# A change to a kernel

A Trainium2 kernel in Tile for eight cores. Each change is traced through the code before it is run; then its result is given, and at the end why.

## The inputs

From the reference program:

~~~python
kernel_name = 'mk_xattn_seq_d1_seqx_r2_4d67ff'
~~~

The reference program's inputs, by name, type and shape, before any split over the cores:

~~~text
x: bfloat16 [8, 224, 512]
ctx_1024: bfloat16 [8, 750, 512]
L0_xattn_Wq: bfloat16 [512, 512]
L0_xattn_bq: bfloat16 [512]
L0_xattn_Wk: bfloat16 [512, 512]
L0_xattn_bk: bfloat16 [512]
L0_xattn_Wv: bfloat16 [512, 512]
L0_xattn_bv: bfloat16 [512]
L0_xattn_Wo: bfloat16 [512, 512]
L0_xattn_bo: bfloat16 [512]
L0_xattn_gamma: bfloat16 [512]
L0_xattn_beta: bfloat16 [512]
~~~

## The kernel

This version passes the check below.

~~~python
import numpy as np
from concourse import mybir
import concourse.bass as bass
from concourse.replica_groups import get_dma_mask_from_physical, logical_to_physical_core_id
from concourse.libnrt import PhysicalAddress
BF = mybir.dt.bfloat16
F32 = mybir.dt.float32
ACT = mybir.ActivationFunctionType
ALU = mybir.AluOpType
B8 = ("core_a", "core_b", "hbm")
def input_shard_spec():
    return {"x": (B8, None, None), "ctx_1024": (B8, None, None)}
def kernel(tc, ins, outs):
    nc = tc.nc
    x, ctx = ins["x"], ins["ctx_1024"]
    out = outs[0]
    Wq, Wk, Wv, Wo = (ins["L0_xattn_W" + n] for n in "qkvo")
    bq, bk, bv, bo = (ins["L0_xattn_b" + n] for n in "qkvo")
    gamma, beta = ins["L0_xattn_gamma"], ins["L0_xattn_beta"]
    H, D, NK, KT = 16, 32, 750, 6
    QO, QN = (0, 126), (126, 98)
    OVER = KT * 128 - NK
    PIECES = tuple(
        (ch, rows, slice(256 * f, 256 * f + 256))
        for ch, n in enumerate(QN)
        for f in range(2)
        for rows in (slice(0, n // 2), slice(n // 2, n))
    )
    ZMAX = 1e18
    MK = 4
    SLOT = 2304
    SCALE = 1.0 / float(np.sqrt(np.float32(D)))
    with (
        tc.tile_pool(name="sb", bufs=1) as sb,
        tc.tile_pool(name="work", bufs=2) as wk,
        tc.tile_pool(name="psS", bufs=3, space=bass.MemoryType.PSUM) as psS,
        tc.tile_pool(name="psP", bufs=2, space=bass.MemoryType.PSUM) as psP,
    ):
        c2 = ctx[:, :, :].rearrange("b s d -> (b s) d")
        x2 = x[:, :, :].rearrange("b s d -> (b s) d")
        cT = sb.tile([128, 4, KT * 128], BF, name="cT")
        xT = sb.tile([128, 4, 224], BF, name="xT")
        WT = {n: sb.tile([128, 4, 512], BF, name="WT" + n) for n in "qkvo"}
        xin = sb.tile([128, 2, 512], BF, name="xin")
        w0 = {n: sb.tile([128, 512], BF, name="w0" + n) for n in "qk"}
        brow = sb.tile([8, 128], BF, name="brow")
        for i, bb in enumerate((bq, bk)):
            nc.gpsimd.dma_start(out=brow[4 * i : 4 * i + 4, :], in_=bb[:].rearrange("(t p) -> t p", p=128))
        nc.sync.dma_start(out=w0["k"][:], in_=Wk[0:128, :])
        nc.scalar.dma_start(out=xin[0 : QN[0], 0, :], in_=x2[0 : QN[0], :])
        nc.scalar.dma_start(out=w0["q"][:], in_=Wq[0:128, :])
        nc.scalar.dma_start(out=xin[0 : QN[1], 1, :], in_=x2[QO[1] : 224, :])
        for i, lo in enumerate((0, 256, NK - 256)):
            nc.sync.dma_start_transpose(out=cT[:, :, 256 * i : 256 * i + 256], in_=c2[lo : lo + 256, :])
        nc.sync.dma_start_transpose(out=WT["k"][:, :, 128:512], in_=Wk[128:512, :])
        nc.sync.dma_start_transpose(out=WT["q"][:, :, 128:512], in_=Wq[128:512, :])
        nc.sync.dma_start_transpose(out=WT["v"][:], in_=Wv[:, :])
        bvb = sb.tile([128, 512], BF, name="bvb")
        gab = sb.tile([128, 512], BF, name="gab")
        beb = sb.tile([128, 512], BF, name="beb")
        nc.sync.dma_start(out=bvb[:], in_=bv[:].partition_broadcast(128))
        nc.sync.dma_start_transpose(out=WT["o"][:], in_=Wo[:, :])
        nc.sync.dma_start(out=gab[:], in_=gamma[:].partition_broadcast(128))
        nc.sync.dma_start(out=beb[:], in_=beta[:].partition_broadcast(128))
        nc.scalar.preload_act_table_set("natural_log_exp_and_others")
        warm = sb.tile([128, 512], BF, name="warm")
        nc.vector.memset(warm[:], 0.0)
        ident = sb.tile([128, 128], BF, name="ident")
        nc.gpsimd.memset(ident[:], 0.0)
        nc.gpsimd.affine_select(
            out=ident[:], in_=ident[:], compare_op=ALU.not_equal, fill=1.0, base=0,
            pattern=[[-1, 128]], channel_multiplier=1,
        )
        idb = [sb.tile([n + 1, n], BF, name=f"idb{n}") for n in QN]
        for t, n in zip(idb, QN):
            nc.gpsimd.affine_select(
                out=t[:], in_=ident[0 : n + 1, 0:n], compare_op=ALU.not_equal, fill=1.0, base=-n,
                pattern=[[0, n]], channel_multiplier=1,
            )
        for a in range(2):
            nc.gpsimd.dma_start(out=xin[QN[a] : QN[a] + 1, a, :], in_=bo[:].unsqueeze(0))
        ones = sb.tile([128, 2, 32], BF, name="ones")
        nc.vector.memset(ones[:], 1.0)
        nc.vector.memset(ones[0:OVER, 1, :], 0.0)
        keep = sb.tile([128, 1], F32, name="keep")
        nc.vector.memset(keep[:], 1.0)
        nc.vector.memset(keep[0:OVER, :], 0.0)
        bvk = sb.tile([128, 512], BF, name="bvk")
        every = [sb.tile([n, 8, 512], BF, name=f"every{c}") for c, n in enumerate(QN)]
        redone = [sb.tile([n, 8, 512], BF, name=f"redone{c}") for c, n in enumerate(QN)]
        Va = sb.tile([128, KT, 512], BF, name="Va")
        P = sb.tile([128, 4 * KT, 4, 224], BF, name="P")
        KTt = sb.tile([128, 4, KT * 128], BF, name="KTt")
        AGAIN = slice(MK * 128, MK * 128 + OVER)
        nc.gpsimd.memset(KTt[:, :, AGAIN], 0.0)
        QT = sb.tile([128, 4, 224], BF, name="QT")
        bias = sb.tile([128, 8], F32, name="bias")
        epst = sb.tile([128, 1], F32, name="epst")
        nc.vector.memset(epst[:], 1e-5)
        L = sb.tile([128, 4, 224], F32, name="L")
        cs = sb.tile([128, 6], F32, name="cs")
        okc = sb.tile([128, 6], BF, name="okc")
        fl = sb.tile([16, 1], mybir.dt.int32, name="fl")
        flags = sb.tile([16, 8, 1], mybir.dt.int32, name="flags")
        anyf = sb.tile([1, 8], mybir.dt.int32, name="anyf")
        OT = sb.tile([128, 4, 224], BF, name="OT")
        wps = psS.tile([128, 2, 512], F32, name="S")
        def warm_up(k):
            for _ in range(k):
                nc.tensor.matmul(wps[:, 0, :], warm[:, 0:128], warm[:], start=True, stop=True)
        def t_x(a):
            n = QN[a]
            ps = psS.tile([128, 4, 512], BF, name="S")[:, :, 0:128]
            for c in range(4):
                nc.tensor.transpose(ps[:, c, 0:n], xin[0:n, a, c * 128 : (c + 1) * 128], ident[0:n, 0:n])
            (nc.vector.tensor_copy if a else nc.scalar.copy)(xT[:, :, QO[a] : QO[a] + n], ps[:, :, 0:n])
        def t_w0(n):
            ps = psS.tile([128, 4, 512], BF, name="S")[:, :, 0:128]
            for c in range(4):
                nc.tensor.transpose(ps[:, c, :], w0[n][:, c * 128 : (c + 1) * 128], ident[:])
            (nc.vector.tensor_copy if n == "k" else nc.scalar.copy)(WT[n][:, :, 0:128], ps[:])
        def t_bias():
            ps = psP.tile([128, 16], BF, name="mm")
            nc.tensor.transpose(ps[:, 0:8], brow[:], ident[0:8, 0:8])
            nc.vector.tensor_copy(bias[:], ps[:, 0:8])
        def q_proj(m):
            ps = psP.tile([128, 224], F32, name="mm")
            for c in range(4):
                nc.tensor.matmul(
                    ps[:], WT["q"][:, c, m * 128 : (m + 1) * 128], xT[:, c, :], start=(c == 0), stop=(c == 3)
                )
                yield 224
            if m == 0:
                nc.scalar.activation(QT[:, m, :], ps[:], ACT.Identity, bias=bias[:, m : m + 1])
            else:
                nc.vector.tensor_scalar(QT[:, m, :], ps[:], bias[:, m : m + 1], None, ALU.add)
        def k_proj(m, lo, n):
            parts = [(max(lo, a), min(lo + n, b)) for a, b in ((0, AGAIN.start), (AGAIN.stop, KT * 128))]
            parts = [slice(a, b) for a, b in parts if a < b]
            ps = psP.tile([128, n], F32, name="mm")
            for p in parts:
                to = ps[:, p.start - lo : p.stop - lo]
                for c in range(4):
                    nc.tensor.matmul(
                        to, WT["k"][:, c, m * 128 : (m + 1) * 128], cT[:, c, p], start=(c == 0), stop=(c == 3)
                    )
                    yield p.stop - p.start
            for p in parts:
                to = ps[:, p.start - lo : p.stop - lo]
                nc.vector.tensor_scalar(KTt[:, m, p], to, bias[:, 4 + m : 5 + m], None, ALU.add)
        def v_proj(kt):
            ps = psP.tile([128, 512], F32, name="mm")
            for c in range(4):
                nc.tensor.matmul(
                    ps[:], cT[:, c, kt * 128 : (kt + 1) * 128], WT["v"][:, c, :], start=(c == 0), stop=(c == 3)
                )
                yield 512
            if kt == MK:
                nc.vector.scalar_tensor_tensor(Va[:, kt, :], ps[:], keep[:], bvk[:], ALU.mult, ALU.add)
            else:
                nc.vector.tensor_tensor(Va[:, kt, :], ps[:], bvb[:], ALU.add)
        def s_unit(lo, hi, o=0, n=224):
            k = hi - lo
            ps = [psS.tile([128, 2, 512], F32, name="S") for _ in range(2)]
            for i in range(lo, hi):
                m, kt = divmod(i, KT)
                for j in range(4):
                    r = slice(32 * j, 32 * j + 32)
                    nc.tensor.matmul(
                        ps[j // 2][:, j % 2, (i - lo) * n : (i - lo + 1) * n],
                        KTt[r, m, kt * 128 : (kt + 1) * 128],
                        QT[r, m, o : o + n],
                        start=True,
                        stop=True,
                    )
            for h in range(2):
                yield
                nc.scalar.activation(
                    P[:, lo:hi, 2 * h : 2 * h + 2, o : o + n].rearrange("p i j q -> p j i q"),
                    ps[h][:, :, 0 : k * n].rearrange("p j (i q) -> p j i q", q=n),
                    ACT.Exp,
                    scale=SCALE,
                )
        def pv(ms, ch, pool=psP):
            n, o, k = QN[ch], QO[ch], len(ms)
            qs = slice(o, o + n)
            if pool is psP:
                acc = psP.tile([128, k, 2, n], F32, name="mm")
            else:
                acc = psS.tile([128, 2, 512], F32, name="S")[:, 0:k, 0 : 2 * n].rearrange("p m (z q) -> p m z q", z=2)
            passes = [
                (m, z, kt)
                for m in ms
                for z, kts in ((0, range(KT - 2)), (1, [*z_terms(m, ch), MK]))
                for kt in kts
            ]
            passes += [(m, 0, kt) for m in ms for kt in range(KT - 2, KT)]
            for i, (m, z, kt) in enumerate(passes):
                for j in range(4):
                    h = 4 * m + j
                    nc.tensor.matmul(
                        acc[32 * j : 32 * j + 32, m - ms[0], z, :],
                        ones[:, int(kt is MK), :] if z else Va[:, kt, 32 * h : 32 * h + 32],
                        (P[:, m * KT + kt] if isinstance(kt, int) else kt)[:, j, qs],
                        start=(i == 0),
                        stop=(kt is MK or (z == 0 and kt == KT - 1)),
                        skip_group_check=True,
                    )
                yield n
            mm = slice(ms[0], ms[0] + k)
            R = wk.tile([128, k, 128], F32, name=f"R{k}")
            nc.scalar.activation(L[:, mm, qs], acc[:, :, 1, :], ACT.Ln)
            yield 0
            nc.scalar.activation(
                R[:, 0:k, 0:n], L[:, mm, qs], ACT.Exp, scale=-1.0,
                accum_out=cs[:, 2 + ms[-1] : 3 + ms[-1]] if ch and ms[-1] != 2 else None,
            )
            yield 0
            nc.vector.tensor_tensor(OT[:, mm, qs], acc[:, :, 0, :], R[:, 0:k, 0:n], ALU.mult)
        Zs, Zb = [[sb.tile([128, 4, 224], BF, name=f"z{n}{m}") for m in range(4)] for n in "sb"]
        def z_terms(m, ch):
            if ch == 0 or m < 2:
                return [Zs[m]]
            return [Zs[2], Zb[2]] if m == 2 else [Zb[3], Zs[3], 5]
        def add(eng, z, m, a, b, qs, js=slice(0, 4)):
            p = [P[:, m * KT + t, js, qs] if isinstance(t, int) else t[:, js, qs] for t in (a, b)]
            eng.tensor_tensor(z[:, js, qs], p[0], p[1], ALU.add)
        def z_sum(U):
            V, G = nc.vector, nc.gpsimd
            if U < 8:
                for m in range(2):
                    k = U - 3 * m
                    if k == 2:
                        add(V, Zs[m], m, 0, 1, slice(0, 224))
                        add(G, Zb[m], m, 2, 3, slice(0, 224))
                    elif k == 3:
                        add(G, Zb[m], m, Zb[m], 5, slice(0, 224))
                    elif k == 4:
                        add(V, Zs[m], m, Zs[m], Zb[m], slice(0, 224))
            for ch in range(2):
                k, qs = U - 6 - 3 * ch, slice(QO[ch], QO[ch] + QN[ch])
                if k == 1:
                    add(V, Zs[2], 2, 0, 1, qs)
                    add(G, Zb[2], 2, 2, 3, qs)
                elif k == 2:
                    add(G, Zb[3], 3, 0, 1, qs)
                    add(G, Zb[2], 2, Zb[2], 5, qs)
                elif k == 3 and ch == 0:
                    add(V, Zs[2], 2, Zs[2], Zb[2], qs)
                    add(V, Zs[3], 3, 2, 3, qs)
                    add(G, Zb[3], 3, Zb[3], 5, qs)
                elif k == 4 and ch == 0:
                    add(V, Zs[3], 3, Zs[3], Zb[3], qs)
        zs = {}
        ys = [sb.tile([n, 512], BF, name=f"y{c}") for c, n in enumerate(QN)]
        def out_proj(ch, ms, fs=(0, 1), first=False, last=False):
            n, o = QN[ch], QO[ch]
            for f in fs:
                c = slice(256 * f, 256 * f + 256)
                if first:
                    zs[ch, f] = psP.tile([128, 256], F32, name="mm")[0:n]
                    nc.tensor.matmul(zs[ch, f], idb[ch][:], xin[0 : n + 1, ch, c], start=True, stop=False)
                    yield 256
                for m in ms:
                    nc.tensor.matmul(
                        zs[ch, f], OT[:, m, o : o + n], WT["o"][:, m, c], start=False, stop=(last and m == ms[-1])
                    )
                    yield 256
        def check_sum(col, ch, sign, ms=slice(0, 4)):
            z = L[:, ms, QO[ch] : QO[ch] + QN[ch]]
            junk = wk.tile([128, 4, 128], BF, name="junk")
            nc.scalar.activation(
                junk[:, 0 : z.shape[1], 0 : QN[ch]], z, ACT.Exp, scale=sign, accum_out=cs[:, col : col + 1]
            )
        def flag():
            nc.vector.tensor_scalar(okc[:], cs[:], ZMAX, None, ALU.is_le)
            count = psS.tile([128, 2, 512], F32, name="S")[0:16, 0, 0:1]
            for i in range(6):
                nc.tensor.matmul(count, ones[:, 0, 0:16], okc[:, i : i + 1], start=(i == 0), stop=(i == 5))
            yield
            nc.vector.tensor_scalar(fl[:], count, 128.0 * 6, None, ALU.is_lt)
        class Norm:
            def __init__(self, ch):
                self.ch, self.n = ch, QN[ch]
                shapes = {"st": [128, 2, 6], "mv": [128, 2], "rs": [128, 1], "t": [128, 512]}
                self.st, self.mv, self.rs, self.t = [wk.tile(v, F32, name=k)[0 : self.n] for k, v in shapes.items()]
            def stats(self):
                for f in range(2):
                    nc.vector.bn_stats(self.st[:, f], zs[self.ch, f])
                nc.vector.bn_aggr(self.mv, self.st)
            def center(self, f):
                c = slice(256 * f, 256 * f + 256)
                nc.vector.scalar_tensor_tensor(
                    self.t[:, c], zs[self.ch, f], self.mv[:, 0:1], gab[0 : self.n, c], ALU.subtract, ALU.mult
                )
            def ln(self):
                nc.scalar.activation(self.rs, self.mv[:, 1:2], ACT.Ln, bias=epst[0 : self.n])
            def exp(self):
                nc.scalar.activation(self.rs, self.rs, ACT.Exp, scale=-0.5)
            def y(self, f):
                c = slice(256 * f, 256 * f + 256)
                nc.vector.scalar_tensor_tensor(
                    ys[self.ch][:, c], self.t[:, c], self.rs, beb[0 : self.n, c], ALU.mult, ALU.add
                )
        E = mybir.EngineType
        def run(g):
            for _ in g:
                pass
        def chain(*gs):
            for g in gs:
                yield from g
        def fill(g, budget):
            while budget > 0:
                c = next(g, None)
                if c is None:
                    return
                budget -= c
        with tc.manual_schedule(engines={E.PE, E.Activation, E.DVE, E.Pool}):
            warm_up(6)
            t_w0("k")
            t_x(0)
            t_bias()
            warm_up(1)
            t_w0("q")
            t_x(1)
            run(k_proj(0, 0, 256))
            run(q_proj(0))
            run(k_proj(0, 256, 256))
            order = [k_proj(0, 512, 256), k_proj(1, 0, 384), k_proj(1, 384, 384), q_proj(1)]
            order += [k_proj(2, 0, 384), q_proj(2), k_proj(2, 384, 384), k_proj(3, 0, 384), q_proj(3)]
            order += [k_proj(3, 384, 384)] + [v_proj(kt) for kt in range(KT)]
            g = chain(*order)
            units = [(2 * i, 2 * i + 2, 0, 224) for i in range(6)]
            units += [(lo, lo + 4, QO[c], QN[c]) for c in range(2) for lo in (12, 16, 20)]
            for U, unit in enumerate(units):
                if U == len(units) - 1:
                    break
                run(s_unit(*unit))
                fill(g, {0: 2488, 1: 2360, 2: 2432, 3: 2232, 4: 1664}.get(U, SLOT))
                z_sum(U)
                if U == 3:
                    nc.gpsimd.tensor_copy(bvk[:], bvb[:])
                    nc.gpsimd.memset(bvk[0:OVER, :], 0.0)
                if U == 8:
                    nc.gpsimd.memset(flags[:], 0)
                    for e in every:
                        nc.gpsimd.memset(e[:, 0, 0:2], 0.0)
            run(g)
            n0, n1 = QN
            z_sum(U)
            run(pv((0, 1), 0))
            g2, g3 = pv((2,), 0), pv((3,), 0, psS)
            fill(g2, 8 * n0)
            fill(g3, 8 * n0)
            run(g2)
            run(g3)
            run(s_unit(*unit))
            add(nc.gpsimd, Zs[3], 3, 2, 3, slice(QO[1], 224))
            check_sum(0, 0, 1.0)
            for f in range(2):
                run(out_proj(0, [0, 1], (f,), first=True))
            for f in range(2):
                run(out_proj(0, [2, 3], (f,), last=True))
            g, g2, g3 = pv((0, 1), 1, psS), pv((2,), 1, psS), pv((3,), 1, psS)
            fill(g, 16 * n1)
            fill(g2, 9 * n1)
            fill(g3, 10 * n1)
            norm = Norm(0)
            norm.stats()
            norm.center(0)
            norm.center(1)
            norm.ln()
            next(g)
            norm.exp()
            next(g)
            norm.y(0)
            run(g)
            next(g2), next(g3), next(g2), next(g3)
            run(g2)
            run(g3)
            norm.y(1)
            run(out_proj(1, [], first=True))
            run(out_proj(1, [0, 1], (0,)))
            run(out_proj(1, [0], (1,)))
            run(out_proj(1, [2, 3], (0,), last=True))
            run(out_proj(1, [1, 2, 3], (1,), last=True))
            check_sum(2, 1, 1.0)
            check_sum(1, 0, -1.0)
            check_sum(4, 1, -1.0, slice(2, 3))
            norm, verdict = Norm(1), flag()
            norm.stats()
            next(verdict)
            norm.ln()
            norm.exp()
            norm.center(0)
            run(verdict)
            norm.y(0)
            norm.center(1)
            norm.y(1)
        def softmax_with_max():
            nc.vector.tensor_copy(KTt[:, :, AGAIN], KTt[:, :, AGAIN.start - OVER : AGAIN.start])
            for ch in range(2):
                n, o = QN[ch], QO[ch]
                for m in range(4):
                    acc = psP.tile([128, 128], F32, name="mm")
                    for j in range(4):
                        h = 4 * m + j
                        r = slice(32 * j, 32 * j + 32)
                        s = psS.tile([128, 2, 512], F32, name="S")
                        for hf in range(2):
                            nc.tensor.matmul(
                                s[0:n, hf, 0:384], QT[r, m, o : o + n], KTt[r, m, 384 * hf : 384 * hf + 384],
                                start=True, stop=True,
                            )
                        p = wk.tile([128, KT, 128], BF, name="slowp")
                        pt = wk.tile([128, KT, 128], BF, name="slowpt")
                        mx = wk.tile([128, 2], F32, name="slowm")
                        nc.vector.reduce_max(mx[0:n, 0:1], s[0:n, :, 0:384], axis=mybir.AxisListType.XY)
                        nc.vector.tensor_scalar(mx[0:n, 0:1], mx[0:n, 0:1], -SCALE, None, ALU.mult)
                        pf = p[0:n].rearrange("q t k -> q (t k)")
                        nc.scalar.activation(
                            pf.rearrange("q (f k) -> q f k", f=2), s[0:n, :, 0:384], ACT.Exp, bias=mx[0:n, 0:1], scale=SCALE
                        )
                        nc.vector.memset(p[0:n, MK, 0:OVER], 0.0)
                        nc.vector.reduce_sum(mx[0:n, 1:2], pf, axis=mybir.AxisListType.X)
                        nc.vector.reciprocal(mx[0:n, 1:2], mx[0:n, 1:2])
                        nc.vector.tensor_scalar(pf, pf, mx[0:n, 1:2], None, ALU.mult)
                        tp = psS.tile([128, KT, 128], BF, name="S")
                        for kt in range(KT):
                            nc.tensor.transpose(tp[:, kt, 0:n], p[0:n, kt, :], ident[0:n, 0:n])
                        nc.vector.tensor_copy(pt[:, :, 0:n], tp[:, :, 0:n])
                        for kt in range(KT):
                            nc.tensor.matmul(
                                acc[r, 0:n], Va[:, kt, 32 * h : 32 * h + 32], pt[:, kt, 0:n],
                                start=(kt == 0), stop=(kt == KT - 1),
                            )
                    nc.vector.tensor_copy(OT[:, m, o : o + n], acc[:, 0:n])
                run(out_proj(ch, [0, 1, 2, 3], first=True, last=True))
                norm = Norm(ch)
                norm.stats()
                norm.ln()
                norm.exp()
                for f in range(2):
                    norm.center(f)
                    norm.y(f)
        groups = [list(range(8))]
        NP = len(PIECES)
        with (
            tc.collective(
                replica_groups=groups, shared_outs=[e[:] for e in every + redone] + [flags[:]], sems=NP + 8
            ) as cc,
            tc.manual_schedule(engines={E.SP}),
        ):
            FLAGS, REDONE = cc.sems[NP], [None, *cc.sems[NP + 1 :]]
            def arms(engines):
                for arm in tc.SwitchCoreId(engines, n=128):
                    base = arm.logical - arm.logical % 8
                    yield arm.logical % 8, [logical_to_physical_core_id(base + r) for r in range(8)]
            def mask(rank, phys):
                return get_dma_mask_from_physical(phys[rank], phys[0])
            def send(dst, src, sem, rank, phys):
                to = PhysicalAddress.from_phys(phys[0])
                cc.remote_dma(
                    dst, src, remote_sem=sem, pid=to.pnc, routing_id=to.rid, dma_engine_mask=mask(rank, phys)
                )
            def send_piece(i, rank, phys):
                ch, rows, cols = PIECES[i]
                send(every[ch][rows, rank, cols], ys[ch][rows, cols], cc.sems[i], rank, phys)
            def own_rows(eng, ch, c=slice(0, 512)):
                eng.dma_start(out=out[0, QO[ch] : QO[ch] + QN[ch], c], in_=ys[ch][:, c])
            def receive(sem, into, phys):
                cc.wait_inc(sem, sum(mask(r, phys).bit_count() for r in range(1, 8)), acquire=[into])
            def receive_piece(i, phys):
                ch, rows, cols = PIECES[i]
                receive(cc.sems[i], every[ch][rows, :, cols], phys)
                to = slice(QO[ch] + rows.start, QO[ch] + rows.stop)
                nc.sync.dma_start(out=out[1:8, to, cols].rearrange("r p f -> p r f"), in_=every[ch][rows, 1:8, cols])
            def load(v, engines):
                return nc.values_load(v, engines=engines, min_val=0, max_val=7)
            for rank, phys in arms([E.Pool, E.SP]):
                if rank == 0:
                    cc.wait_entry_barrier(synchronizes=[e[:] for e in every + redone] + [flags[:]])
                    for i in range(NP):
                        if i == NP // 2:
                            own_rows(nc.sync, 1)
                            receive(FLAGS, flags[:], phys)
                        elif i in (0, 2):
                            own_rows(nc.sync, 0, PIECES[i][2])
                        receive_piece(i, phys)
                    for k in (4, 2, 1):
                        src = flags[0:1, :, 0] if k == 4 else anyf
                        nc.gpsimd.tensor_tensor(anyf[:, 0:k], src[:, 0:k], src[:, k : 2 * k], ALU.add)
                    with tc.If(load(anyf[0:1, 0:1], (E.Pool,)) != 0):
                        slow = [load(flags[0:1, r, 0:1], (E.Pool,)) for r in range(8)]
                        for r in range(1, 8):
                            with tc.If(slow[r] != 0):
                                cc.wait_inc(
                                    REDONE[r], 2 * mask(r, phys).bit_count(), acquire=[e[:, r] for e in redone]
                                )
                                for ch in range(2):
                                    nc.gpsimd.dma_start(
                                        out=out[r, QO[ch] : QO[ch] + QN[ch], :], in_=redone[ch][:, r, :]
                                    )
                else:
                    for i in range(NP):
                        if i == NP // 2:
                            send(flags[:, rank], fl[:], FLAGS, rank, phys)
                        send_piece(i, rank, phys)
            with tc.If(load(fl[0:1, 0:1], (E.PE, E.Activation, E.DVE, E.Pool)) != 0):
                softmax_with_max()
                for rank, phys in arms([E.Pool]):
                    for ch in range(2):
                        if rank == 0:
                            own_rows(nc.gpsimd, ch)
                        else:
                            send(redone[ch][:, rank], ys[ch][:], REDONE[rank], rank, phys)
~~~

## The check

Each version is built for the chip and then run in the instruction-level simulator with its race detector on. The run must end, and the outputs must be finite and agree with the reference within bounds. A version can fail by a data race, a semaphore race, a deadlock, NaN or inf, wrong values, a read of memory that it has not written, or a refusal by the build. The simulator fills memory that was never written with NaN and refuses most reads of bytes that still belong to an earlier tile. Tile gives a tile its slot at its first write; tiles of one tag take their slots in the order in which the code first writes them, while other ready work may be reordered; a deadlock over slots is found when the kernel is built. The race detector takes semaphore waits and drains, with what follows from them, as order. Queue order serves between TensorE's matmuls and transposes, except in the row-tile case below; on another engine it does not order a compute instruction's write after an earlier compute instruction's read, whatever the distance. It also counts as data races, when nothing orders them, two engines on one PSUM bank and 32-partition quadrant, reads included; two matmuls from different row tiles of one tiling mode into one bank and quadrant; and two Pool instructions in which different Q7 cores both read or both write the same 16 partitions, the cores being counted from each operand's start partition. A wait on an engine's compute instruction covers its earlier compute instructions. Most reads of SBUF or PSUM bytes last written under another tensor's name are refused, padding included.

## Change 1, to the kernel above

~~~diff
--- before.py
+++ after.py
@@ -181,13 +181,13 @@
                     ACT.Exp,
                     scale=SCALE,
                 )
-        def pv(ms, ch, pool=psP):
+        def pv(ms, ch, into=None):
             n, o, k = QN[ch], QO[ch], len(ms)
             qs = slice(o, o + n)
-            if pool is psP:
+            if into is None:
                 acc = psP.tile([128, k, 2, n], F32, name="mm")
             else:
-                acc = psS.tile([128, 2, 512], F32, name="S")[:, 0:k, 0 : 2 * n].rearrange("p m (z q) -> p m z q", z=2)
+                acc = into[:, 0:k, 0 : 2 * n].rearrange("p m (z q) -> p m z q", z=2)
             passes = [
                 (m, z, kt)
                 for m in ms
@@ -221,7 +221,7 @@
         def z_terms(m, ch):
             if ch == 0 or m < 2:
                 return [Zs[m]]
-            return [Zs[2], Zb[2]] if m == 2 else [Zb[3], Zs[3], 5]
+            return [Zs[2], Zb[2]] if m == 2 else [2, 3, 5, Zb[3]]
         def add(eng, z, m, a, b, qs, js=slice(0, 4)):
             p = [P[:, m * KT + t, js, qs] if isinstance(t, int) else t[:, js, qs] for t in (a, b)]
             eng.tensor_tensor(z[:, js, qs], p[0], p[1], ALU.add)
@@ -349,22 +349,24 @@
             n0, n1 = QN
             z_sum(U)
             run(pv((0, 1), 0))
-            g2, g3 = pv((2,), 0), pv((3,), 0, psS)
+            banks = psS.tile([128, 2, 512], F32, name="S")
+            g2, g3 = pv((2,), 0, banks[:, 0:1]), pv((3,), 0, banks[:, 1:2])
             fill(g2, 8 * n0)
             fill(g3, 8 * n0)
             run(g2)
             run(g3)
             run(s_unit(*unit))
-            add(nc.gpsimd, Zs[3], 3, 2, 3, slice(QO[1], 224))
             check_sum(0, 0, 1.0)
             for f in range(2):
                 run(out_proj(0, [0, 1], (f,), first=True))
             for f in range(2):
                 run(out_proj(0, [2, 3], (f,), last=True))
-            g, g2, g3 = pv((0, 1), 1, psS), pv((2,), 1, psS), pv((3,), 1, psS)
+            g, g2, g3 = (
+                pv(ms, 1, psS.tile([128, 2, 512], F32, name="S")) for ms in ((0, 1), (2,), (3,))
+            )
             fill(g, 16 * n1)
             fill(g2, 9 * n1)
-            fill(g3, 10 * n1)
+            fill(g3, 11 * n1)
             norm = Norm(0)
             norm.stats()
             norm.center(0)
~~~

### Trace

1. The hunks, in order.
   - `pv(ms, ch, into=None)`: the pool argument becomes a target. With none, `acc` is a `psP` "mm" tile; otherwise it is a view `into[:, 0:k, 0 : 2 * n]` of PSUM that the caller owns.
   - `z_terms`: for `ch == 1`, `m == 3` the list goes from `[Zb[3], Zs[3], 5]` to `[2, 3, 5, Zb[3]]`.
   - Tail, chunk 0: `banks`, one "S" tile of two banks, holds both `g2` and `g3`. `g2` leaves `psP`, and `g3` no longer has its own "S" tile.
   - The Pool `add` into `Zs[3]` over columns 126..223 is removed.
   - Tail, chunk 1: the three "S" tiles are made in a generator expression and handed to `pv`; the fill for `g3` goes from `10 * n1` to `11 * n1`.

2. Shapes of the views. `banks[:, 0:1]` is [128, 1, 512], and with k = 1, n = 126 the slice `[:, 0:1, 0:252]` splits into z = 2, q = 126. That is 1008 bytes from the start of the first bank. `banks[:, 1:2]` starts 2048 bytes further on, at the next bank. Chunk 1 gives k = 2 or 1 with 2n = 196, inside 512. Every matmul output `acc[32 * j : 32 * j + 32, m - ms[0], z, :]` stays in one bank: m - ms[0] is 0 for the single-m calls and 0 or 1 for `(0, 1)`. The shapes hold. No call still passes a pool: `pv((0, 1), 0)` takes the default.

3. Does one group's clear reach the other in the shared tile? `start=(i == 0)` is set on the first pass for each j, so on each of the four quadrants. The Trainium skill's PSUM page says such a matmul clears the bits of the whole 2 KiB bank containing its output, on the quadrants written, and only that bank. `g2` clears bank 0 of `banks` and `g3` bank 1. `fill(g2, 8 * n0)` is followed by `fill(g3, 8 * n0)`, so `g3`'s clear comes while `g2` is finished but unread; it touches neither `g2`'s bits nor its data. Inside one bank, z = 0 uses columns 0..125 and z = 1 columns 126..251. The first z = 1 pass finds clear bits and overwrites, and later ones add.

4. Pass counts against the fills. Chunk 0, m = 2: z = 0 over kt 0..3 is 4, z = 1 over `[Zs[2], MK]` is 2, and kt 4, 5 add 2, total 8. For m = 3 `ch == 0` returns `[Zs[3]]`, again 8. Chunk 1, `(0, 1)`: 2 × (4 + 2) + 2 × 2 = 16. m = 2: 4 + 3 + 2 = 9. m = 3: 4 + 5 + 2 = 11, matching the new `11 * n1`. So each fill stops at the yield after the last matmul. The interleaved `next(g)` and `next(g2), next(g3)` calls then step through Ln and Exp as intended.

5. Is the denominator for m = 3, chunk 1 still complete? The passes are kt = 2, 3, 5, `Zb[3]`, 4. `Zb[3]` in columns 126..223 is P0 + P1: for U = 11, ch = 1, k = 11 - 6 - 3 = 2, and `add(G, Zb[3], 3, 0, 1, qs)` runs. The step that adds tile 5 to `Zb[3]` is guarded by `k == 3 and ch == 0`, so it does not run for chunk 1 and tile 5 is not counted twice. All six terms appear once. `int(kt is MK)` is 1 only for 4, so the mask `ones[:, 1, :]` goes to tile 4 alone. The integers 2, 3, 5 select `P[:, 18 + kt]`, bf16 and [128, 98] after `[:, j, qs]`. Dropping one bf16 rounding changes the values only slightly, toward exactness.

6. Who writes those P entries before the read? Unit 11 is (20, 24, 126, 98), so it writes P 20..23, that is m = 3, t = 2..5, in exactly the columns read. `run(s_unit(*unit))` comes before the chunk 1 passes, and the ordering of PE behind ACT is Tile's. P 18 and 19 come from unit 10, before the `z_sum(U)` that forms `Zb[3]`. Closed by `run(s_unit(*unit))`.

7. Does anything still read the removed half of `Zs[3]`? For m = 3, chunk 1 no longer lists it. Chunk 0 reads only columns 0..125, written by the `k == 3` and `k == 4` branches at U = 9 and 10. `z_sum` also writes only `qs` of chunk 0. So no unwritten bytes are read. The lost Pool instruction also gave PE a wait on Pool. PE now needs `Zb[2]` and `Zb[3]`, both written in `z_sum(11)`, and Tile derives those waits from the accesses themselves.

8. Slots of "S", three of them. Unit 10 has two tiles, freed after its exps; `banks` takes one slot; unit 11 takes two. Then `g`, `g2`, `g3` of chunk 1 need three. Could a PE write wait for a release that lies behind it? `banks` is released by the OT product of `g3`, issued by `run(g3)` before `run(s_unit(*unit))`. That product needs the eight passes of `g3`, earlier on PE, and Ln and Exp on ACT, behind only unit 10's exps and earlier `pv` work. Unit 11's exps come next on ACT, and need only unit 11's matmuls. All these precede the chunk 1 passes on their queues. The verdict's `count` tile comes after the three are consumed. No cycle.

9. The eager `psS.tile` calls: three tiles exist before the first of them is written. Slots go at first write, and the first writes come as g, g2, g3, the order of the fills. The call order therefore takes nothing early.

10. Slots of "mm", two. `pv((0, 1), 0)` takes one, and `zs[0, 0]`, `zs[0, 1]` follow with `g2` out of the way. The second needs at most the release of `pv((0, 1), 0)` after its OT product, already issued on DVE. `zs[0, 0]` stays alive until `norm.center(0)`, `zs[0, 1]` until `norm.center(1)`. The chunk 1 `pv` calls use "S", so nothing asks for a third "mm" slot before then; `out_proj(1, ...)` comes after `norm.center(1)`.

11. PSUM collisions. While PE writes bank 1 of `banks` for `g3`, an overlap with a read of bank 0 would be on another bank, which the skill's PSUM page says runs clean. ACT's Ln and DVE's product on the same bank are a chain through L and R. The passes of `pv` use 128 rows, so one row tile writes each bank; unit 11's row tiles keep a bank each through `ps[j // 2][:, j % 2, ...]`. When slots pass between the two uses, the release waits on the readers, which themselves wait on the matmuls.

12. Other users. `check_sum`, `flag` and the accumulator columns `cs[:, 5:6]` for `(3,)` and `cs[:, 3:4]` for `(0, 1)` are unchanged, since `pv` still uses `ms[-1]`. The slow path uses its own tiles. Total PSUM stays at 3 × 2 + 2 × 1 = 8 banks.

13. Weighing. No fault was found. The riskiest new access is the pair of accumulation groups in one "S" tile; it is closed by `banks[:, 0:1]` and `banks[:, 1:2]` being whole separate banks. The next is the direct reading of P 20, 21 and 23, closed by `run(s_unit(*unit))`. The forecast is that the version passes.

Verdict before the run: it passes the check (chance of passing: 94 in 100).

### Result

The version read memory that it had not written, or went out of bounds.

~~~text
concourse.bass_interp.WorkerFailure: Worker process crashed during simulation: 1 (exit code 1), 2 (exit code 1), 3 (exit code 1), 4 (exit code 1), 5 (exit code 1), 6 (exit code 1), 7 (exit code 1), 8 (exit code 1)
Worker 1 raised RuntimeError: Attempt to read data for psum tensor S_728 (id: 54) accessed memory that's potentially conflicting with
- S_621 (line 352, id: 49)
(The other workers' errors are in this exception's `raised`, and on stderr.)
~~~

## Trying a fix

The message has S_728 reading bytes still belonging to S_621, whose line 352 is `banks`. S_728 is likely chunk 1's (0, 1) target. There `acc[..., m - ms[0], z, :]` puts m = 1 in bank 1, but `start=(i == 0)` clears only bank 0. Before the change chunk 0's `g3` used only bank 0 of its slot; bank 1 kept score-matmul state, where the last start cleared columns 0..195 and set 294..391, so m = 1 overwrote. Now `g3` fills `banks[:, 1:2]`, setting bits on columns 0..251, and m = 1 adds to its stale sums. A repair can clear each bank at its group's first pass. Doing so in `pv` keeps the shared tile; the default "mm" target holds both m in one bank and must keep one start.

~~~diff
--- before.py
+++ after.py
@@ -203,5 +203,5 @@
                         ones[:, int(kt is MK), :] if z else Va[:, kt, 32 * h : 32 * h + 32],
                         (P[:, m * KT + kt] if isinstance(kt, int) else kt)[:, j, qs],
-                        start=(i == 0),
+                        start=(i == 0 or (into is not None and z == 0 and kt == 0)),
                         stop=(kt is MK or (z == 0 and kt == KT - 1)),
                         skip_group_check=True,
~~~

The new start falls on pass 0 for every single-m call, as before, and also on pass 6 of (0, 1) in chunk 1, the first write to bank 1. It clears no live sums: m = 0 lies in bank 0, and the "mm" call is excluded. Pass counts, fills and slots stay equal. What remains is a slot or ordering fault hidden behind the first; the recount of tiles shows none. Chance of passing: 92 in 100.

The patched version passed the check.

The run confirms that starting m = 1 in its own bank ends the refused read, and that no second fault hid behind it in the simulator; the patched version was not run on a chip. It cures the fault and gives up nothing of the change: shared `banks`, direct P terms and fills all stay. It adds no wait. No other `pv` call needs it, since each of them writes a single bank, which its pass `i == 0` starts.

## Why change 1 failed

Counting the PSUM tiles in the order of their `tile()` calls makes `banks` the 49th and the (0, 1) tile of chunk 1 the 54th, which are the two ids in the message, so the tile that the try called likely is the one.

The deciding rule is in the Trainium skill's PSUM page: without `first_mm`, a matmul adds where the bit is set. Before the change only the bits left by a score unit protected bank 1. A chip would add the stale sums too (not run).

The trace in hindsight. Step 3 stopped short. What it says of the two groups in `banks` holds, but it tested `start=(i == 0)` only for them, each confined to one bank. It never applied the clear to the `(0, 1)` group of chunk 1, although step 2 had noted that `m - ms[0]` is 0 or 1 in that call, which in an "S" tile means two banks with one starting pass. Step 3's phrase "only that bank" already held the answer.

Step 11 closed slot reuse by release order alone. Waiting for the readers orders the accesses but clears no bits. Step 13 therefore named the wrong riskiest access and closed it by bank separation, which is true but beside the fault. The slot, pass and denominator counts in steps 4, 5 and 8 stand, and the patched version leaves them as they were.

To carry over. When a change gives a PSUM slot a new earlier tenant, check for each bank and quadrant of the later accumulating tile that its own first matmul there has the start flag, or else which written bits the earlier matmuls there left set in its columns.
